# A change to a kernel

A Trainium2 kernel in Tile. Each change is traced through the code before it is run; then its result is given, and at the end why.

## The inputs

From the reference program:

~~~python
kernel_name = 'mk_adj_resnorm_d2_adj_256_068f74'
~~~

The reference program's inputs, by name, type and shape:

~~~text
x: float32 [2708, 256]
adj: float32 [2708, 2708]
L0_gnn_W1: float32 [64, 256]
L0_gnn_W2: float32 [64, 64]
L0_gnn_W3: float32 [64, 256]
L0_gnn_U1: float32 [2, 256, 256]
L0_gnn_U2: float32 [2, 256, 256]
L0_gnn_ln_g: float32 [256]
L0_gnn_ln_b: float32 [256]
L1_gnn_W: float32 [4, 256, 64]
L1_gnn_a: float32 [4, 128, 1]
~~~

## The kernel

This version passes the check below. Parts that the changes do not touch are left out, as marked.

~~~python
from contextlib import ExitStack
import concourse.bass as bass
import concourse.tile as tile
from concourse import mybir
from concourse.masks import make_identity
from concourse._compat import with_exitstack
F32 = mybir.dt.float32
BF16 = mybir.dt.bfloat16
I32 = mybir.dt.int32
AF = mybir.ActivationFunctionType
ALU = mybir.AluOpType
AX = mybir.AxisListType
PSUM = bass.MemoryType.PSUM
P = 128
TOP_P = 0.9
LN_EPS = 1e-5
NEG_SLOPE = 0.2
CHUNK = 512
CHUNKS_0, SORTED_0 = 16, 56
CHUNKS_1, SORTED_1 = 28, 48
SEGS = 7
GUESS = (-15.51493, 1.904322, -0.01908268)
STEP = (0.8376, 6.606, 0.9177, 3.68, 3.28)
JUMP = (0.665, 13.0, 0.2)
NARROW = 26.0
SPEND_BETWEEN, SPEND_1 = 14, (12, 11, 11, 12, 11, 11)
HELD, WAITING = 6, 4
SIDE = 32
LN2 = 0.6931471805599453
Z_LOW, Z_HIGH = 1e-25, 1e30
# ... lines 31 to 47 left out
):
    nc = tc.nc
    N, D = x.shape
    DA = w1T.shape[1]
    STEPS = u1T.shape[0]
    H, _, FO = gat_w.shape
    DC = D // P
    NT = (N + P - 1) // P
    rows = [P] * 16 + [110] * 6
    assert sum(rows) == N and len(rows) == NT
    off = [sum(rows[:t]) for t in range(NT + 1)]
    chunks = [(c, min(CHUNK, N - c)) for c in range(0, N, CHUNK)]
    HT = NT // 2
# ... lines 61 to 67 left out
    const = ctx.enter_context(tc.tile_pool(name="const", bufs=1))
    small = ctx.enter_context(tc.tile_pool(name="small", bufs=4))
    def by_tile(dst, src, nt0=0, nt1=NT):
        t = nt0
        while t < nt1:
            u = t
            while u < nt1 and rows[u] == rows[t]:
                u += 1
            nc.sync.dma_start(
                dst[: rows[t], t - nt0 : u - nt0, :],
                src[off[t] : off[u]].rearrange("(t p) d -> p t d", p=rows[t]),
            )
            t = u
    HALF, PAIRS = D // 2, NT // 2
    xe = const.tile([P, NT, D + 2], F32, name="xe")
    for one in (HALF, D + 1):
        nc.gpsimd.memset(xe[:, :, one : one + 1], 1.0)
    wx = const.tile([P, DC, D + 2 * H], F32, name="wx")
    ident = const.tile([P, P], F32, name="ident")
    make_identity(nc, ident)
    minus_half = const.tile([P, 1], F32, name="minus_half")
    nc.gpsimd.memset(minus_half, -0.5)
    sb, tj, s_src = (const.tile([P, NT, H], F32, name=k) for k in ("sb", "tj", "s_src"))
    kept = ctx.enter_context(tc.tile_pool(name="kept", bufs=1, space=bass.MemoryType.DRAM))
    vd = [kept.tile([P, D], F32, name=f"v_{t}") for t in range(NT)]
    xd = kept.tile([P, NT, D], F32, name="xd")
    bad = const.tile([1, 1], I32, name="bad")
    g_sb = const.tile([P, D], F32, name="g_sb")
    b_sb = const.tile([P, D], F32, name="b_sb")
    LATE = 3
    x_late = const.tile([P, LATE, D], F32, name="x_late")
    engines = {nc.tensor.engine, nc.scalar.engine, nc.vector.engine, nc.gpsimd.engine}
    def load_x(dst):
        step = 4
        for t0 in range(0, NT, step):
            by_tile(dst[:, t0:, 0:D], x, t0, min(t0 + step, NT))
    def layernorm(dst, src, m):
        st = small.tile([P, 6], F32, name="ln_st")
        nc.vector.bn_stats(st[:m], src)
        mv = small.tile([P, 2], F32, name="ln_mv")
        nc.vector.bn_aggr(mv[:m], st[:m])
        ve = small.tile([P, 1], F32, name="ln_ve")
        nc.vector.tensor_scalar(ve[:m], mv[:m, 1:2], LN_EPS, None, op0=ALU.add)
        rs = small.tile([P, 1], F32, name="ln_rs")
# ... lines 112 to 116 left out
    def layernorm_beside(dst, src, m):
        col = {k: small.tile([P, 1], F32, name=f"lb_{k}")[:m] for k in ("nm", "sq", "rs", "nb")}
        nm, sq, rs, nb = col.values()
        nc.scalar.activation(dst, src, AF.Copy, accum_out=sq)
        nc.gpsimd.tensor_scalar(nm, sq, -1.0 / D, None, op0=ALU.mult)
        yield
        nc.scalar.activation(dst, src, AF.Square, bias=nm, accum_out=sq)
        nc.gpsimd.tensor_scalar(sq, sq, 1.0 / D, LN_EPS, op0=ALU.mult, op1=ALU.add)
        nc.gpsimd.tensor_tensor(rs, sq, minus_half[:m], op=ALU.pow)
        nc.gpsimd.tensor_mul(nb, nm, rs)
        yield
        nc.scalar.activation(dst, src, AF.Identity, scale=rs, bias=nb)
    def sources(t, pool, room, queue=nc.sync, src=None):
# ... lines 130 to 134 left out
        xT = pool.tile([P, DC, P], F32, name="xT")
# ... lines 136 to 146 left out
        vt = pool.tile([P, D], F32, name="cs")
# ... lines 148 to 153 left out
    def norms(t, hh, xt):
        m = rows[t]
        yield from layernorm(hh, hh, m)
        nc.gpsimd.tensor_mul(hh, hh, g_sb[:m])
        nc.gpsimd.tensor_add(hh, hh, xt[:m])
        yield
        yield from layernorm(hh, hh, m)
        yield
        yield
    GT = 8
    spans = [list(range(g, min(g + GT, NT))) for g in range(0, NT, GT)]
    GW = GT * rows[0]
    assert all(rows[t] == rows[span[0]] for span in spans for t in span)
    shared = [
        kept.tile([len(span) * H, rows[span[0]]], F32, name=f"shared{g}")
        for g, span in enumerate(spans)
    ]
    line = const.tile([GT * H, P], F32, name="line")
    def share(g, tr):
        span, m = spans[g], rows[spans[g][0]]
        k = len(span) * H
        nc.tensor.transpose(
            tr[:k, 0, :m],
            s_src[:m, span[0] : span[-1] + 1, :].rearrange("p t h -> p (t h)"), ident[:m, :m],
        )
        nc.scalar.activation(line[:k, :m], tr[:k, 0, :m], AF.Exp, scale=1.0 - NEG_SLOPE)
        nc.sync.dma_start(shared[g], line[:k, :m])
    def spread(g, r):
        lines = shared[g].rearrange("(t h) m -> h t m", h=H)
        n = len(spans[g]) * rows[spans[g][0]]
        for k in range(2):
            for h in range(2):
                nc.sync.dma_start(
                    r[k][:, h, :n].rearrange("p (t m) -> p t m", t=len(spans[g])),
                    lines[2 * k + h].partition_broadcast(P),
                )
    first = list(range(GT, NT - LATE)) + list(range(GT)) + list(range(NT - LATE, NT))
    def neighbours(g, j, adjp):
        k = rows[j]
        i0, i1 = off[spans[g][0]], off[spans[g][-1] + 1]
        bar = adjp.tile([P, NT - HT, P], F32, name="blk")
        bar = bar.rearrange("p t d -> p (t d)")[:k, : i1 - i0]
        nc.sync.dma_start(bar, adjT[off[j] : off[j + 1], i0:i1])
        nc.scalar.activation(bar, bar, AF.Sign)
        nc.scalar.activation(bar, bar, AF.Square)
        if j in spans[g]:
            own = bar[:, off[j] - i0 : off[j + 1] - i0]
            nc.vector.tensor_tensor(own, own, ident[:k, :k], op=ALU.max)
        return bar
    def room(pool):
        return [
            pool.tile([P, N], F32, name="e")[:, : 2 * GW].rearrange("p (h i) -> p h i", h=2)
            for _ in range(2)
        ]
    def turned(e, m, n, pool, ps, copy):
        grp = groups[n]
        tr = ps.tile([P, 4, P], F32, name="tr")
        for q, t in enumerate(grp):
            nc.tensor.transpose(
                tr[: rows[t], q, :m], e[:m, off[t] : off[t + 1]], ident[:m, :m]
            )
        eT = pool.tile([P, 4, P], F32, name="eT")
        k = rows[grp[0]]
        copy(eT[:k, : len(grp), :m], tr[:k, : len(grp), :m])
        return eT
    def weigh(acc, ahead, m, value, turn_next, between=None):
        for n, grp in enumerate(groups):
            eT, ahead = ahead, turn_next(n + 1)
            for q, t in enumerate(grp):
                nc.tensor.matmul(
                    acc, eT[: rows[t], q, :m], value(t),
                    start=(t == 0), stop=(t == NT - 1),
                )
            if between:
                between(n)
        return ahead
    def general_layer0():
        with ExitStack() as l0:
            rowp = l0.enter_context(tc.tile_pool(name="rowp", bufs=2))
            w0 = l0.enter_context(tc.tile_pool(name="w0", bufs=1))
            w1_sb = w0.tile([P, DC, DA], F32, name="w1_sb")
            w3_sb = w0.tile([P, DC, DA], F32, name="w3_sb")
            w2_sb = w0.tile([P, DA], F32, name="w2_sb")
            u_sb = w0.tile([P, STEPS, 2, DC, D], F32, name="u_sb")
# ... lines 238 to 246 left out
            NB = 24
            halves = w0.tile([P, NB], F32, name="halves")
            for k in range(NB):
                nc.gpsimd.memset(halves[:, k : k + 1], 2.0 ** (-k))
            keep = l0.enter_context(tc.tile_pool(name="keep", bufs=1))
            ep = l0.enter_context(tc.tile_pool(name="ep", bufs=2))
            wk = l0.enter_context(tc.tile_pool(name="wk", bufs=1))
            tpp = l0.enter_context(tc.tile_pool(name="tpp", bufs=4))
            adjp = l0.enter_context(tc.tile_pool(name="adjp", bufs=2))
            ps_lg = l0.enter_context(tc.tile_pool(name="ps_lg", bufs=2, space=PSUM))
            ps_tr = l0.enter_context(tc.tile_pool(name="ps_tr", bufs=2, space=PSUM))
            ps_ac = l0.enter_context(tc.tile_pool(name="ps_ac", bufs=2, space=PSUM))
            ps_sm = l0.enter_context(tc.tile_pool(name="ps_sm", bufs=2, space=PSUM))
            qT = keep.tile([P, N], F32, name="qT")
            kT = keep.tile([P, N], F32, name="kT")
            xf1 = keep.tile([P, NT, D], F32, name="xf1")
            xa1 = keep.tile([P, NT, D], F32, name="xa1")
            rinv = keep.tile([P, NT], F32, name="rinv")
            def project(s, t, src):
                m = rows[t]
                lo, hi = s * DA, (s + 1) * DA
                tp = ps_sm.tile([P, DC, P], F32, name="sm")
                for c in range(DC):
                    nc.tensor.transpose(tp[:, c, :m], src[:m, c * P : (c + 1) * P], ident[:m, :m])
                xT = rowp.tile([P, DC, P], F32, name="xT")
                nc.scalar.copy(xT[:, :, :m], tp[:, :, :m])
                pj = ps_sm.tile([P, 3, P], F32, name="sm")
# ... lines 274 to 279 left out
                h1 = rowp.tile([P, P], F32, name="h1")
                nc.scalar.copy(h1[lo:hi, :m], pj[lo:hi, 0, :m])
                nc.scalar.copy(kT[lo:hi, off[t] : off[t + 1]], pj[lo:hi, 1, :m])
                nc.tensor.matmul(
                    pj[lo:hi, 2, :m], w2_sb[lo:hi, :], h1[lo:hi, :m], start=True, stop=True
                )
                nc.scalar.copy(qT[lo:hi, off[t] : off[t + 1]], pj[lo:hi, 2, :m])
            def scores(s, t):
                m = rows[t]
                lo, hi = s * DA, (s + 1) * DA
                e = ep.tile([P, N], F32, name="e")
                for c0, w in chunks:
                    lg = ps_lg.tile([P, CHUNK], F32, name="lg")
                    nc.tensor.matmul(
                        lg[:m, :w], qT[lo:hi, off[t] : off[t + 1]], kT[lo:hi, c0 : c0 + w],
                        start=True, stop=True,
                    )
                    nc.scalar.copy(e[:m, c0 : c0 + w], lg[:m, :w])
                nmx = small.tile([P, 1], F32, name="nmx")
                nc.vector.tensor_reduce(nmx[:m], e[:m], axis=AX.X, op=ALU.max, negate=True)
                z = small.tile([P, 1], F32, name="z")
                nc.scalar.activation(e[:m], e[:m], AF.Exp, bias=nmx[:m], accum_out=z[:m])
                tau = small.tile([P, 1], F32, name="tau")
                nc.vector.tensor_scalar(tau[:m], z[:m], TOP_P, None, op0=ALU.mult)
                return e, tau
            def top_p(t, e, tau):
                m = rows[t]
                cand = small.tile([P, 1], F32, name="cand")
                mass = small.tile([P, 1], F32, name="mass")
                hit = small.tile([P, 1], F32, name="hit")
                nc.vector.memset(cand, 2.0 ** (-15 + 8))
                def evaluate():
                    scr = wk.tile([P, N], F32, name="scr")
                    nc.vector.scalar_tensor_tensor(
                        scr[:m], e[:m], cand[:m], e[:m],
                        op0=ALU.is_ge, op1=ALU.mult, accum_out=mass[:m],
                    )
# ... lines 317 to 327 left out
                bits = small.tile([P, NB], F32, name="bits")
# ... lines 329 to 346 left out
                same = wk.tile([P, N], BF16, name="same")
                n_same = small.tile([P, 1], F32, name="n_same")
# ... lines 349 to 352 left out
                ntheta = small.tile([P, 1], F32, name="ntheta")
                nc.vector.tensor_scalar(ntheta[:m], theta[:m], -1.0, None, op0=ALU.mult)
                rth = small.tile([P, 1], F32, name="rth")
                nc.vector.reciprocal(rth[:m], theta[:m])
                above = small.tile([P, 1], F32, name="above")
# ... lines 358 to 360 left out
                need = small.tile([P, 1], F32, name="need")
# ... lines 362 to 364 left out
                count = wk.tile([P, N], F32, name="scr")
# ... lines 366 to 375 left out
                rden = small.tile([P, 1], F32, name="rden")
                nc.vector.reciprocal(rden[:m], mass[:m])
                return rden
            def attend(t, e, rden, cur, dst):
                m = rows[t]
                ac = ps_ac.tile([P, CHUNK], F32, name="ac")
                def turn_next(n):
                    return turned(e, m, n, tpp, ps_tr, nc.scalar.copy) if n < len(groups) else None
                weigh(ac[:m, :D], turn_next(0), m, lambda j: cur[: rows[j], j, 0:D], turn_next)
                nc.scalar.activation(dst, ac[:m, :D], AF.Copy, scale=rden[:m])
            def walk(s, t, dst):
                m = rows[t]
                blk = adjp.tile([P, NT, P], F32, name="blk")
                by_tile(blk[:, :, :m], adjT[:, off[t] : off[t + 1]])
                cur, w = (xe, D + 1) if s == 0 else (xf1, D)
                ac = ps_ac.tile([P, CHUNK], F32, name="ac")
# ... lines 392 to 397 left out
                if s == 0:
                    rsum = small.tile([P, 1], F32, name="rsum")
                    nc.vector.tensor_scalar(rsum[:m], ac[:m, D : D + 1], 1.0, None, op0=ALU.add)
                    nc.vector.reciprocal(r, rsum[:m])
                own = rowp.tile([P, D], F32, name="own")
                nc.vector.tensor_add(own[:m], ac[:m, :D], cur[:m, t, 0:D])
                nc.vector.tensor_scalar(dst, own[:m], r, None, op0=ALU.mult)
            def finish(t, xf2, xa2):
                m = rows[t]
                terms = (xf1[:m, t, :], xa1[:m, t, :], xf2[:m], xa2[:m])
                yT = rowp.tile([P, STEPS * 2 * DC, P], F32, name="yT")
                for n in range(STEPS):
                    tp = ps_sm.tile([P, 2 * DC, P], F32, name="sm")
# ... lines 411 to 417 left out
                zp = ps_ac.tile([P, CHUNK], F32, name="ac")
# ... lines 419 to 425 left out
                hh = rowp.tile([P, D], F32, name="hh")
# ... lines 427 to 434 left out
            for s in range(STEPS):
                cur = xe if s == 0 else xa1
                ahead = scores(s, 0)
                for t in range(NT):
# ... lines 439 to 444 left out
                    else:
                        xf = rowp.tile([P, D], F32, name="xf2")
                        xa = rowp.tile([P, D], F32, name="xa2")
# ... lines 448 to 454 left out
            for t in range(NT):
                for _ in sources(t, rowp, lambda: ps_tr.tile([P, 4, P], F32, name="tr")):
                    pass
    def fast_layer0(ep, adjp):
        l0 = ExitStack()
        heldp, finp, rowp, tpp, w0, keep, sortp, keepb, wk = (
            l0.enter_context(tc.tile_pool(name=name, bufs=bufs))
            for name, bufs in (
                ("heldp", HELD), ("finp", 2), ("rowp", 2), ("tpp", 3), ("w0", 1),
                ("keep", 1), ("sortp", 1), ("keepb", 1), ("wk", 1),
            )
        )
        BW = PAIRS * P
        ps_lg, ps_wk, ps_at, ps_tr = (
            l0.enter_context(tc.tile_pool(name=name, bufs=bufs, space=PSUM))
            for name, bufs in (("ps_lg", 2), ("ps_wk", 1), ("ps_at", 1), ("ps_tr", 1))
        )
        HN = N // 2
# ... lines 473 to 476 left out
        u_sb = w0.tile([P, 2, DC, STEPS, D], F32, name="u_sb")
        wkqk = w0.tile([P, DC, 3, DA], F32, name="wkqk")
        tmp = heldp.tile([P, D], F32, name="xa1")
        w1_raw = tmp[:, 0:P].rearrange("p (c e) -> p c e", c=DC)
        w2_sb = tmp[:DA, P : P + DA]
        w1_sb = heldp.tile([P, D], F32, name="xa1")[:DA].rearrange("p (c d) -> p c d", c=DC)
# ... lines 483 to 486 left out
        xm = keep.tile([P, NT, D], F32, name="xm")
        load_x(xm)
        for s in range(STEPS):
            for k, u in enumerate((u1T, u2T)):
                nc.sync.dma_start(u_sb[:, k, :, s], u[s].rearrange("(c p) e -> p c e", p=P))
        nc.sync.dma_start(g_sb, ln_g.partition_broadcast(P))
        nc.sync.dma_start(b_sb, ln_b.partition_broadcast(P))
        def constant(name, value, width=1, pool=w0):
            c = pool.tile([P, width], F32, name=name)
            nc.gpsimd.memset(c, value)
            return c
# ... lines 498 to 502 left out
        place = w0.tile([P, 8], F32, name="place")
# ... lines 504 to 512 left out
        wants = const.tile([P, NT, SEGS], F32, name="wants")
        haves = const.tile([P, NT, SEGS], F32, name="haves")
        nc.gpsimd.memset(wants, 0.0)
        nc.gpsimd.memset(haves, 0.0)
        ba = keepb.tile([P, NT, D], F32, name="ba")
        qT = keep.tile([P, N], F32, name="qT")
        dram = l0.enter_context(tc.tile_pool(name="dram", bufs=1, space=bass.MemoryType.DRAM))
        c1 = [dram.tile([P, D], F32, name=f"c1_{t}") for t in range(NT)]
        c2 = [dram.tile([P, D], F32, name=f"c2_{t}") for t in range(NT)]
        c3 = {t: dram.tile([P, D], F32, name=f"c3_{t}") for t in range(NT - WAITING)}
        kT = [wk.tile([P, HN], F32, name="junk"), keep.tile([P, HN], F32, name="kT1")]
        rinv = keep.tile([P, NT], F32, name="rinv")
        BLOCKS = ("D11", "S2", "S3", "S1", "D22", "S4")
        mixed = {
            (key, i): dram.tile([P, PAIRS * rows[2 * i]], F32, name=f"{key}_{i}")
            for key in BLOCKS for i in range(PAIRS)
        }
        xmd = dram.tile([P, NT, D], F32, name="xmd")
# ... lines 531 to 537 left out
        def free_bank():
            if walking:
                return ps_lg.tile([P, 2, CHUNK], F32, name="lg")[:, 0].rearrange(
                    "p (a b) -> p a b", a=4
                )
            turns_taken[0] ^= 1
            return ps_wk.tile([P, CHUNK], F32, name=f"walk{turns_taken[0]}").rearrange(
                "p (a b) -> p a b", a=4
            )
        J_PARTS = ((0, 8, P), (8, PAIRS, 110))
        def compact(flat, m):
            return flat[:, : PAIRS * m].rearrange("p (j d) -> p j d", d=m)
        def new_block(m):
            blk = adjp.tile([P, NT - HT, P], F32, name="blk")
            return compact(blk.rearrange("p t d -> p (t d)"), m)
        def fetch(dst, t, odd):
            cols = adjT[:, off[t] : off[t + 1]]
            for j0, j1, k in J_PARTS:
                src = cols[off[2 * j0] : off[2 * j1]].rearrange(
                    "(j two p) d -> two p j d", two=2, p=k
                )
                nc.sync.dma_start(dst[:k, j0:j1, :], src[odd])
        def put(key, i, src):
            to = compact(mixed[key, i], rows[2 * i])
            for j0, j1, k in J_PARTS:
                nc.sync.dma_start(to[:k, j0:j1, :], src[:k, j0:j1, :])
        def get(key, i, dst):
            at = compact(mixed[key, i], rows[2 * i])
            for j0, j1, k in J_PARTS:
                nc.sync.dma_start(dst[:k, j0:j1, :], at[:k, j0:j1, :])
        def mixes():
            pieces_ = ((0, 4, P), (4, 8, P), (8, PAIRS, 110))
            def load(i):
                m = rows[2 * i]
                b11, b21, b22 = (new_block(m) for _ in range(3))
                both = wk.tile([P, 2 * BW], F32, name="scr")
                b12, n = compact(both[:, :BW], m), compact(both[:, BW:], m)
                if i == 0:
                    for b in (b11, b21, b22, b12):
                        nc.gpsimd.memset(b[:, :, 0:1], 0.0)
                for b, t, odd in (
                    (b11, 2 * i, 0), (b21, 2 * i + 1, 0), (b22, 2 * i + 1, 1), (b12, 2 * i, 1)
                ):
                    fetch(b, t, odd)
                return b11, b12, b21, b22, n
# ... lines 583 to 608 left out
        def query_weights():
            tr = free_bank()
            for c in range(DC):
                nc.tensor.transpose(tr[:DA, c, :], w1_raw[:, c, :], ident)
            nc.vector.tensor_copy(w1_sb, tr[:DA, 0:DC, :])
            for c in range(DC):
                tr = free_bank()
                nc.tensor.matmul(
                    tr[:, 0, :DA], w1_sb[:, c, :], w2_sb, start=True, stop=True
                )
                nc.vector.tensor_copy(wkqk[:, c, 1], tr[:, 0, :DA])
# ... lines 620 to 633 left out
        def turn(src, m, tp, copy, xT=None):
            if xT is None:
                xT = rowp.tile([P, DC, P], F32, name="xT")
            for c in range(DC):
                nc.tensor.transpose(
                    tp[:, c, :m], src[:m, c * P : (c + 1) * P], ident[:m, :m]
                )
            copy(xT[:, :, :m], tp[:, 0:DC, :m])
            return xT
        def scores(s, t):
            m = rows[t]
            cols = slice(off[t], off[t + 1])
            e = ep.tile([P, N], F32, name="e")
            halves = e.rearrange("p (h n) -> p h n", h=2)
            zp = small.tile([P, 3], F32, name="zp")
            for n, (c0, w) in enumerate(pieces):
                lg = ps_lg.tile([P, 2, CHUNK], F32, name="lg")
# ... lines 651 to 668 left out
        def new(name, m):
            return small.tile([P, 1], F32, name=name)[:m]
        def tally(t, e, rth, func, name):
            m = rows[t]
            acc = new(name, m)
            junk = wk.tile([P, HN], F32, name="junk").bitcast(BF16)
            nc.scalar.activation(
                junk[:m], e[:m], func, scale=rth, bias=minus1[:m], accum_out=acc
            )
            return acc
# ... lines 679 to 700 left out
            nc.gpsimd.tensor_mul(g, g, pos)
            nc.gpsimd.tensor_scalar(g, g, 1.0 + STEP[0], STEP[3], op0=ALU.add, op1=ALU.min)
            nc.gpsimd.tensor_scalar(g, g, STEP[2], None, op0=ALU.max)
            nc.gpsimd.tensor_tensor(g, g, power[:m], op=ALU.pow)
            nc.gpsimd.tensor_mul(rth1, rth, g)
            sign = tally(t, e, rth1, AF.Sign, "sign")
            yield
            over = tally(t, e, rth1, AF.Relu, "over")
            yield
            return rth1, sign, over
        def bound(t, e, z, tau, rth, sign, over):
            m = rows[t]
            inv, kept, g, hi, huge = (new(k, m) for k in ("inv", "kept", "g", "hi", "huge"))
            nc.vector.tensor_scalar(
                inv, sign, 0.5, N / 2 + 0.5, op0=ALU.mult, op1=ALU.add
            )
            nc.vector.reciprocal(inv, inv)
            nc.vector.scalar_tensor_tensor(
                kept, tau, rth, over, op0=ALU.mult, op1=ALU.subtract
            )
            nc.vector.tensor_scalar(g, kept, -JUMP[0], JUMP[1], op0=ALU.mult, op1=ALU.add)
            nc.vector.tensor_scalar(g, g, inv, 1.0 + JUMP[0], op0=ALU.mult, op1=ALU.add)
            nc.vector.tensor_scalar(g, g, JUMP[2], None, op0=ALU.max)
            nc.vector.reciprocal(hi, rth)
            nc.vector.scalar_tensor_tensor(hi, hi, g, g, op0=ALU.mult, op1=ALU.mult)
            nc.vector.tensor_scalar(huge, kept, NARROW, 1e38, op0=ALU.is_lt, op1=ALU.mult)
            nc.vector.tensor_add(hi, hi, huge)
            low, rest = new("low", m), new("rest", m)
            scr = wk.tile([P, N], F32, name="scr")
            nc.vector.scalar_tensor_tensor(
                scr[:m], e[:m], hi, e[:m], op0=ALU.is_lt, op1=ALU.mult, accum_out=low
            )
            nc.vector.tensor_sub(rest, low, z)
            nc.vector.tensor_add(rest, rest, tau)
            return scr, rest
        def candidates(s, t, src):
            m = rows[t]
            size = -(-N // parts[s])
            cand = sortp.tile([P, CHUNKS_1, 8], F32, name="cand")[:m, : parts[s]]
            for n in range(parts[s]):
                if n == parts[s] // 2:
                    yield
                nc.vector.max(cand[:, n, :], src[:m, n * size : min(N, (n + 1) * size)])
            return cand
        def settle(s, t, e, cand, tau):
            m = rows[t]
            want = sorted_[s]
            _, nxt, most, above, left = (f[:m, t : t + 1] for f in facts[s])
            nc.vector.tensor_reduce(most, cand[:, :, 7], axis=AX.X, op=ALU.max)
            flat = cand.rearrange("p n k -> p (n k)")
            work = sortp.tile([P, CHUNKS_1 * 8], F32, name="work")[:m, : parts[s] * 8]
            top = sortp.tile([P, SORTED_0], F32, name="top")[:m, :want]
            for k in range(0, want, 8):
                nc.vector.max(top[:, k : k + 8], work if k else flat)
                if k + 8 < want:
                    nc.vector.match_replace(work, top[:, k : k + 8], work if k else flat, 0.0)
            sums = sortp.tile([P, SORTED_0], F32, name="sums")[:m, :want]
            nc.vector.tensor_tensor_scan(sums, top, top, 0.0, op0=ALU.add, op1=ALU.max)
            nc.vector.scalar_tensor_tensor(
                sums, sums, tau, top, op0=ALU.subtract, op1=ALU.is_ge, accum_out=left
            )
            nc.vector.tensor_tensor_reduce(
                sums, sums, top, 1.0, 0.0, op0=ALU.mult, op1=ALU.max, accum_out=nxt
            )
            nc.vector.tensor_scalar(
                sums, top, nxt, None, op0=ALU.is_gt, op1=ALU.add, accum_out=above
            )
            key = e
            if s:
                yield
                need = new("need", m)
                upto = small.tile([P, SEGS], F32, name="upto")[:m]
                nc.vector.tensor_add(need, above, left)
                nc.vector.tensor_scalar(
                    need, need, -1.0, float(want), op0=ALU.mult, op1=ALU.add
                )
                nc.vector.tensor_scalar(work, flat, nxt, None, op0=ALU.is_equal)
                nc.vector.tensor_reduce(
                    haves[:m, t], work.rearrange("p (s k) -> p s k", s=SEGS),
                    axis=AX.X, op=ALU.add,
                )
                nc.vector.tensor_tensor_scan(
                    upto, haves[:m, t], haves[:m, t], 0.0, op0=ALU.add, op1=ALU.max
                )
                nc.vector.tensor_sub(upto, haves[:m, t], upto)
                nc.vector.tensor_scalar(wants[:m, t], upto, need, None, op0=ALU.add)
                few = sortp.tile([P, SEGS, 8], F32, name="few")[:m]
                none = sortp.tile([P, SEGS, 8], F32, name="none")[:m]
                nc.vector.tensor_tensor(
                    few, place[:m].unsqueeze(1).to_broadcast([m, SEGS, 8]),
                    wants[:m, t].unsqueeze(2).to_broadcast([m, SEGS, 8]), op=ALU.is_lt,
                )
                nc.vector.tensor_scalar(none, few, -1.0, None, op0=ALU.add)
                nc.vector.scalar_tensor_tensor(
                    few, few, nxt, none, op0=ALU.mult, op1=ALU.add
                )
                yield
                key = wk.tile([P, N], F32, name="scr")
                for k in range(SEGS):
                    cut = slice(k * seg, min(N, (k + 1) * seg))
                    nc.vector.match_replace(key[:m, cut], few[:, k, :], e[:m, cut], 3e38)
            yield
            den, rden = new("den", m), new("rden", m)
            nc.vector.scalar_tensor_tensor(
                e[:m], key[:m], nxt, e[:m], op0=ALU.is_gt, op1=ALU.mult, accum_out=den
            )
            nc.vector.reciprocal(rden, den)
            return rden
        def search(s, t):
            e, z, tau = yield from scores(s, t)
            if s:
                seen = yield from survey(t, e, z, tau)
                src, rest = bound(t, e, z, tau, *seen)
            else:
                src, rest = e, tau
            yield
            cand = yield from candidates(s, t, src)
            yield
            ready[t] = e, (yield from settle(s, t, e, cand, rest))
        def halves_of(t, m):
            return xe[:m, t, :].rearrange("p (h c) -> p h c", h=2)[:, :, 0:HALF]
        second = slice(HALF + 1, D + 1)
        flat = xm.rearrange("p t d -> p (t d)")
        t3 = flat[:, : PAIRS * HALF].rearrange("p (j c) -> p j c", c=HALF)
        t2, t4 = (
            flat[:, k * PAIRS * HALF : (k + 1) * PAIRS * HALF].rearrange("p (j c) -> p j c", c=HALF)
            for k in (1, 2)
        )
        fourth = flat[:, 3 * PAIRS * HALF :]
        def operand(odd, cols, j0, j1):
            return xe[:, 2 * j0 : 2 * j1, :].rearrange("p (j two) c -> p j two c", two=2)[
                :, :, odd, cols
            ]
        def blend(name, j0, j1, k):
            b11, b12 = operand(0, slice(0, HALF), j0, j1)[:k], operand(0, second, j0, j1)[:k]
            b21, b22 = operand(1, slice(0, HALF), j0, j1)[:k], operand(1, second, j0, j1)[:k]
            u3, u2, u4 = t3[:k, j0:j1], t2[:k, j0:j1], t4[:k, j0:j1]
            if name == "T3":
                nc.vector.tensor_sub(u3, b22, b12)
            elif name == "T2":
                nc.vector.tensor_add(u2, u3, b11)
            elif name == "T1":
                nc.gpsimd.tensor_sub(b12, b12, b11)
            else:
                nc.gpsimd.tensor_sub(u4, b21, u2)
        MOVING = {
            "B11": lambda j, k, w: xe[:k, 2 * j, 0:w],
            "B21": lambda j, k, w: xe[:k, 2 * j + 1, 0:w],
            "B22": lambda j, k, w: xe[:k, 2 * j + 1, second],
            "T1": lambda j, k, w: xe[:k, 2 * j, HALF + 1 : HALF + 1 + w],
            "T2": lambda j, k, w: t2[:k, j, :],
            "T3": lambda j, k, w: t3[:k, j, :],
            "T4": lambda j, k, w: t4[:k, j, :],
        }
        PHASES = (
            ("D11", "B11", 0, True), ("S2", "T2", 1, True), ("A12", "B21", 0, False),
            ("S3", "T3", 1, False), ("S1", "T1", 0, True), ("D22", "T4", 1, True),
            ("S4", "B22", 0, False),
        )
        def walks():
            queue = [(s, i, n) for s in range(STEPS) for i in range(PAIRS) for n in range(7)]
            def load(s, i, n):
                if (s * PAIRS * 7 + i * 7 + n) % 4 == 3:
                    blk = compact(fourth, rows[2 * i])
                else:
                    blk = new_block(rows[2 * i])
                key = PHASES[n][0]
                if key == "A12":
                    fetch(blk, 2 * i, 1)
                else:
                    get(key, i, blk)
                return blk
            def beside(s, t):
                m = rows[t]
                if s and t >= NT - LATE:
                    ca = x_late[:, t - NT + LATE, :]
                    nc.gpsimd.memset(ca[:, 0:1], 0.0)
                else:
                    ca = finp.tile([P, D], F32, name="ca", bufs=4)
                if not s:
                    nc.sync.dma_start(ca[:m], c1[t][:m])
                    return ca, None
                cb = finp.tile([P, D], F32, name="cb")
                nc.sync.dma_start(ca[:m], x[off[t] : off[t + 1], :])
                nc.sync.dma_start(cb[:m], c2[t][:m])
                if t in c3:
                    assert t in stored
                    held[t] = finp.tile([P, D], F32, name="cc")
                    nc.sync.dma_start(held[t][:m], c3[t][:m])
                return ca, cb
            AHEAD = 3
            blocks = [load(*queue[at]) for at in range(AHEAD)]
            walking.append(True)
            yield
            for at, (s, i, n) in enumerate(queue):
                a, b = 2 * i, 2 * i + 1
                m = rows[a]
                _, name, bank, start = PHASES[n]
                while s and (owing & {(t, 0) for t in (NT - 2, NT - 1)} or (n and blending)):
                    yield True
                blk = blocks.pop(0)
                if at + AHEAD < len(queue):
                    blocks.append(load(*queue[at + AHEAD]))
                if n == 0:
                    use = {}
                    xa, xb = (rowp.tile([P, D], F32, name="xw", bufs=4) for _ in range(2))
                if start:
                    use[bank] = ps_wk.tile([P, CHUNK], F32, name=f"walk{(bank + i) % 2}")
                if n == (3 if s else 0):
                    aside = {t: beside(s, t) for t in (a, b)}
                w = HALF + 1 if s == 0 and n in (0, 2, 4) else HALF
                ac = use[bank][:m, :w]
                for j in range(PAIRS):
                    k = rows[2 * j]
                    nc.tensor.matmul(
                        ac, blk[:k, j, :], MOVING[name](j, k, w),
                        start=start and j == 0, stop=j == PAIRS - 1, skip_group_check=True,
                    )
                    if j == PAIRS - 1:
                        left = ac[:, :HALF]
                        if n == 0:
                            nc.scalar.copy(p1[:m], left)
                        elif n == 1:
                            nc.vector.tensor_add(y1[:m], left, p1[:m])
                        elif n == 2:
                            nc.scalar.copy(xa[:m, :HALF], left)
                        elif n == 3:
                            nc.vector.tensor_add(y2[:m], left, p1[:m])
                        elif n == 4:
                            nc.vector.tensor_add(xb[:m, HALF:], left, y2[:m])
                        elif n == 5:
                            nc.vector.tensor_add(xb[:m, :HALF], left, y2[:m])
                        else:
                            nc.vector.tensor_add(xa[:m, HALF:], left, y1[:m])
                        if s == 0 and n in (2, 4):
                            t = a if n == 2 else b
                            nc.vector.reciprocal(rinv[:m, t : t + 1], ac[:, HALF : HALF + 1])
                        if (s, i) == (0, PAIRS - 1):
                            if n in (2, 4, 6):
                                return_rows(n)
                            for t, xw, h in {
                                2: ((a, xa, 0),), 5: ((b, xb, 0),), 6: ((b, xb, 1), (a, xa, 1))
                            }.get(n, ()):
                                owing.add((t, h))
                                doing.append(last_rows(t, xw[:m], aside[t][0], h))
                                next(doing[-1])
                            if n == 6:
                                blending.append(True)
                                doing.append(reblend())
                        else:
                            for t, xw, last in ((b, xb, 5), (a, xa, 6)):
                                if n == last:
                                    doing.append((after_walk0, finish)[s](t, xw[:m], *aside[t]))
                                    next(doing[-1])
                    yield
            walked.append(True)
        def return_rows(n):
            assert len(rows_kept) == NT - 2
            odd, cols = {2: (None, slice(0, HALF)), 4: (0, second), 6: (1, second)}[n]
            src = slice(0, HALF) if n == 2 else slice(HALF, D)
            for t0, t1, k in ((0, 16, P), (16, NT - 2, 110)):
                dst, rows_ = xe[:k, t0:t1, cols], xmd[:k, t0:t1, src]
                if odd is not None:
                    dst, rows_ = (
                        v.rearrange("p (j two) c -> p j two c", two=2)[:, :, odd]
                        for v in (dst, rows_)
                    )
                nc.sync.dma_start(dst, rows_)
        def reblend():
            for name in ("T3", "T2"):
                blend(name, *J_PARTS[0])
            while owing:
                yield
            for name in ("T3", "T2"):
                blend(name, *J_PARTS[1])
            for name in ("T1", "T4"):
                for part in J_PARTS:
                    blend(name, *part)
            blending.clear()
        def after_walk0(t, xw, ca, _):
            m = rows[t]
            yield
            nc.gpsimd.tensor_scalar(xw, xw, rinv[:m, t : t + 1], None, op0=ALU.mult)
            nc.gpsimd.tensor_add(xw, xw, ca[:m])
            nc.gpsimd.dma_start(xmd[:m, t], xw)
            rows_kept.append(t)
        def last_rows(t, xw, ca, h):
            m, cols = rows[t], slice(h * HALF, (h + 1) * HALF)
            yield
            nc.gpsimd.tensor_scalar(
                xw[:, cols], xw[:, cols], rinv[:m, t : t + 1], None, op0=ALU.mult
            )
            nc.gpsimd.tensor_add(halves_of(t, m)[:, h, :], xw[:, cols], ca[:m, cols])
            owing.remove((t, h))
        pair = []
        def after_attention0(t, xa):
            m = rows[t]
            yield
            if t % 2 == 0:
                pair[:] = [rowp.tile([P, DC, 2 * P], F32, name="xT2", bufs=1)]
            both = pair[0]
            xT = both[:, :, m * (t % 2) : m * (t % 2 + 1)]
            tp = free_bank()
            turn(xa, m, tp, nc.scalar.copy, xT)
            yield
            if t % 2:
                pj = free_bank().rearrange("p a b -> p (a b)")
                project(1, off[t - 1], 2 * m, pj, both, nc.scalar.copy, nc.scalar.copy)
                yield
            terms2(t, xT)
        def terms1(t, xT):
            m = rows[t]
            cy = free_bank().rearrange("p a b -> p (a b)")
            for c in range(DC):
                nc.tensor.matmul(
                    cy[:m], xT[:, c, :], u_sb[:, 0, c].rearrange("p s e -> p (s e)"),
                    start=(c == 0), stop=(c == DC - 1),
                )
            cs = rowp.tile([P, D], F32, name="cs")
            nc.scalar.copy(cs[:m], cy[:m, 0:D])
            nc.scalar.copy(
                halves_of(t, m), cy[:m, D : 2 * D].rearrange("p (h c) -> p h c", h=2)
            )
            nc.gpsimd.dma_start(c1[t][:m], cs[:m])
        def terms2(t, xT):
            m = rows[t]
            cy = free_bank().rearrange("p a b -> p (a b)")
            for c in range(DC):
                nc.tensor.matmul(
                    cy[:m], xT[:, c, :m], u_sb[:, 1, c].rearrange("p s e -> p (s e)"),
                    start=(c == 0), stop=(c == DC - 1),
                )
            cs = rowp.tile([P, D], F32, name="cs")
            nc.scalar.copy(cs[:m], cy[:m, 0:D])
            nc.scalar.copy(ba[:m, t, :], cy[:m, D : 2 * D])
            nc.gpsimd.dma_start(c2[t][:m], cs[:m])
        def finish(t, xw, ca, cb):
            m = rows[t]
            yield
            nc.scalar.activation(xw, xw, AF.Copy, scale=rinv[:m, t : t + 1])
            while t not in held or (t >= NT - LATE and not walked):
                yield
            late = t >= NT - LATE
            xt = xe[:m, t, 0:D] if late else lines[t % len(lines)][:m]
            nc.gpsimd.tensor_add(xt, ca[:m], cb[:m])
            nc.gpsimd.tensor_add(xt, xt, xw)
            nc.gpsimd.tensor_add(xt, xt, held.pop(t)[:m])
            nc.gpsimd.tensor_add(ca[:m], ca[:m], b_sb[:m])
            if not late:
                yield
                yield from norms(t, xt, ca)
                yield from sources(t, rowp, free_bank, src=xt)
                nc.sync.dma_start(xd[:m, t], xt)
        going, doing, stored, owing = [], [], set(), set()
        early, walked, blending, begun, rows_kept = [], [], [], [], []
        ready, held = {}, {}
        stream, mixing = walks(), mixes()
        owed = [0]
        def advance(parts):
            for g in list(parts):
                if next(g, parts) is parts:
                    parts.remove(g)
        def slot(spend, begin=None):
            advance(going)
            if begin and begin[1] < NT:
                going.append(search(*begin))
                next(going[-1])
            advance(doing)
            if begun:
# ... lines 1070 to 1075 left out
        def step(s, cur, spend):
            turned_first = None
            for t in range(NT):
                m = rows[t]
                e, rden = ready[t]
                ac = ps_at.tile([P, CHUNK], F32, name="att")
# ... lines 1082 to 1088 left out
                def between(n):
                    last = n == len(groups) - 1
                    if last:
                        xa = heldp.tile([P, D], F32, name="xa1")
                        nc.scalar.activation(xa[:m], ac[:m, :D], AF.Copy, scale=rden)
                        if s and t in c3:
                            nc.gpsimd.dma_start(c3[t][:m], xa[:m])
                            stored.add(t)
                        elif s:
                            held[t] = xa
                        else:
                            doing.append(after_attention0(t, xa))
# ... lines 1101 to 1110 left out
                def turn_next(n):
                    u = t + n // len(groups)
                    if u == NT:
                        return None
                    return turned(ready[u][0], rows[u], n % len(groups), tpp, ps_tr, nc.scalar.copy)
# ... lines 1116 to 1120 left out
        def layer1_weights():
            tmp = wk.tile([P, N], F32, name="scr")
# ... lines 1123 to 1125 left out
            for c in range(DC):
                nc.sync.dma_start(
                    wg[:, c], gat_w[:, c * P : (c + 1) * P, :].rearrange("h p o -> p h o")
                )
            nc.sync.dma_start(
                ga.rearrange("p h o -> p (h o)"),
                gat_a.rearrange("h o u -> (h o u)").partition_broadcast(P),
# ... lines 1133 to 1144 left out
        def turn_x(grp):
            k = rows[grp[0]]
            w, c0 = k * len(grp), off[grp[0]]
            tp = ps_lg.tile([P, 2, CHUNK], F32, name="lg")
            for c in range(DC):
# ... lines 1150 to 1157 left out
        with tc.manual_schedule(engines=engines):
# ... lines 1159 to 1170 left out
            for n in range(10):
                slot(0, (0, n // 4) if n in (0, 4, 9) else None)
                for t in range(n * NT // 10, (n + 1) * NT // 10):
                    terms1(t, x_turned[:, :, off[t] : off[t + 1]])
            layer1_weights()
            begun.append(True)
# ... lines 1177 to 1188 left out
        def verdict(room):
            good = small.tile([P, 2, NT], F32, name="good")
            for s, r in enumerate(sorted_):
                z, nxt, most, above, left = facts[s]
                ok, more = good[:, s, :], small.tile([P, NT], F32, name="more")
# ... lines 1194 to 1228 left out
            total = small.tile([P, 1], F32, name="total")
# ... lines 1230 to 1241 left out
    def layer1(ep, adjp, r=None, verdict=None, early=()):
        l1 = ExitStack()
        DEEP = 3
        pp, rp, *pj, keep, keep_first = (
            l1.enter_context(tc.tile_pool(name=name, bufs=bufs))
# ... lines 1247 to 1251 left out
        ps_u = l1.enter_context(tc.tile_pool(name="ps_u", bufs=2, space=PSUM))
        ps_v = [
            [
                l1.enter_context(tc.tile_pool(name=f"ps_v{k}{c}", bufs=1, space=PSUM))
# ... lines 1256 to 1259 left out
        def bank(k, c):
            return ps_v[k][c].tile([P, CHUNK], F32, name=f"acc{k}_{c}")
        v = {}
        for t in reversed(first):
            v[t] = (keep_first if t in first[:4] else keep).tile([P, H, FO], F32, name=f"v{t}")
        def aux():
            return ps_u.tile([P, H, P], F32, name="aux")
        def settle(g, t, val, den, u, last):
            m = rows[t]
            cols = slice(off[t] - off[spans[g][0]], off[t + 1] - off[spans[g][0]])
            for q in range(2):
                nc.tensor.transpose(u[:m, q, :], val[:, q, cols], ident)
            nc.tensor.transpose(u[:m, 2, :], den[:, cols], ident)
            rden = small.tile([P, H], F32, name="rden")
# ... lines 1274 to 1276 left out
            res = pp.tile([P, H, FO], F32, name="res", bufs=5)
# ... lines 1278 to 1291 left out
            o = pp.tile([P, D], F32, name="o")[:m]
            if last:
                st = small.tile([P, 6], F32, name="ln_st")[:m]
                mv = small.tile([P, 2], F32, name="ln_mv")[:m]
                ve, rs, nb = (small.tile([P, 1], F32, name=f"ln_{k}")[:m] for k in ("ve", "rs", "nb"))
# ... lines 1297 to 1302 left out
                nc.scalar.activation(o, flat, AF.Identity, scale=rs, bias=nb)
                nc.sync.dma_start(out[off[t] : off[t + 1], :], o)
                return
            yield from layernorm_beside(o, flat, m)
            yield
            nc.scalar.dma_start(out[off[t] : off[t + 1], :], o)
        fast = r is not None
        if r is None:
# ... lines 1311 to 1318 left out
        for span in spans:
            gw = off[span[-1] + 1] - off[span[0]]
            cuts.append([(c, min(CHUNK, gw - c)) for c in range(0, gw, CHUNK)])
        targets, masks, probs, acc = {0: r}, {}, {}, {}
        def mask(n):
            if n < len(order):
                g, _, j = order[n]
                if g == 0:
                    (nc.sync if n < DEEP else nc.scalar).dma_start(
                        v[j][: rows[j]].rearrange("p h o -> p (h o)"), vd[j][: rows[j]]
                    )
                masks[n] = early[n] if n < len(early) else neighbours(g, j, adjp)
        def weights(n):
            if n < len(order):
                g, _, j = order[n]
                k, gw = rows[j], off[spans[g][-1] + 1] - off[spans[g][0]]
                probs[n] = [pj[n % DEEP].tile([P, GW], F32, name=f"pt{h}") for h in range(H)]
                bar = masks.pop(n)
                for h, pt in enumerate(probs[n]):
                    nc.vector.scalar_tensor_tensor(
                        pt[:k, :gw], targets[g][h // 2][:k, h % 2, :gw], tj[:k, j, h : h + 1],
                        bar, op0=ALU.max, op1=ALU.mult,
                    )
        def values(n, heads):
            g, at, j = order[n]
            k, at = rows[j], dict(start=(at == 0), stop=(at == NT - 1), skip_group_check=True)
            for c, (c0, w) in enumerate(cuts[g]):
                for h in heads:
                    for o in range(0, FO, SIDE):
                        to = h % 2 * FO + o
                        nc.tensor.matmul(
                            acc[h // 2][c][to : to + SIDE, :w],
                            v[j][:k, h, o : o + SIDE], probs[n][h][:k, c0 : c0 + w], **at,
                        )
        def denominators(n):
            g, at, j = order[n]
            k, at = rows[j], dict(start=(at == 0), stop=(at == NT - 1), skip_group_check=True)
            for c, (c0, w) in enumerate(cuts[g]):
                for h in range(H):
                    nc.tensor.matmul(
                        acc[2][c][h * SIDE : (h + 1) * SIDE, :w],
                        sb[:k, j, h : h + 1].to_broadcast([k, SIDE]),
                        probs[n][h][:k, c0 : c0 + w], **at,
                    )
            del probs[n]
        def prepared(t):
# ... lines 1365 to 1367 left out
            h2 = pp.tile([P, D], F32, name="h2", bufs=LATE)[:m]
            for src, dst in ((hh, h2), (h2, hh)):
# ... lines 1370 to 1372 left out
                st = small.tile([P, 6], F32, name="ln_st")[:m]
                mv = small.tile([P, 2], F32, name="ln_mv")[:m]
                ve, rs, nb = (small.tile([P, 1], F32, name=f"ln_{k}")[:m] for k in ("ve", "rs", "nb"))
# ... lines 1376 to 1392 left out
        def beside(g, i):
# ... lines 1394 to 1401 left out
            if fast and (g, i) == (0, 12):
                nc.gpsimd.memset(xe[:, 0 : NT - LATE, 0:1], 0.0)
                for t0, t1 in ((0, 16), (16, NT - LATE)):
                    nc.sync.dma_start(
                        xe[: rows[t0], t0:t1, 0:D], xd[: rows[t0], t0:t1, :]
                    )
# ... lines 1408 to 1410 left out
            if i == NT // 2 and g + 1 < len(spans):
# ... lines 1412 to 1414 left out
                else:
                    targets[g + 1] = [rp.tile([P, 2, GW], F32, name=f"r{q}") for q in range(2)]
# ... lines 1417 to 1421 left out
        for n in range(0, len(order), 2):
# ... lines 1423 to 1432 left out
            if last:
                val = pp.tile([P, 2, GW], F32, name="val", bufs=1)
                den = pp.tile([P, GW], F32, name="den", bufs=1)
# ... lines 1436 to 1464 left out
    with ExitStack() as both:
        adjp = both.enter_context(tc.tile_pool(name="adjp", bufs=3))
        ep = both.enter_context(tc.tile_pool(name="ep", bufs=3))
# ... lines 1468 to 1471 left out
    with tc.If(flag > 0):
        general_layer0()
        with ExitStack() as again:
            adjp = again.enter_context(tc.tile_pool(name="adjp", bufs=3))
            ep = again.enter_context(tc.tile_pool(name="ep", bufs=3))
            layer1(ep, adjp)
_ARGS = [
# ... lines 1479 to 1491 left out
_OUT = ((2708, 256), "float32")
def kernel(**inputs):
# ... lines 1494 to 1500 left out
    for name, source, order in _ARGS:
# ... lines 1502 to 1504 left out
        args.append(
            nc.dram_tensor(
# ... lines 1507 to 1511 left out
    args.append(nc.dram_tensor("out_0_dram", shape, dt, kind="ExternalOutput").ap())
# ... lines 1513 to 1517 left out
~~~

## The check

Each version is built for the chip and then run in the instruction-level simulator with its race detector on. The run must end, and the outputs must be finite and agree with the reference within bounds. A version can fail by a data race, a semaphore race, a deadlock, NaN or inf, wrong values, a read of memory that it has not written, or a refusal by the build. The simulator fills memory that was never written with NaN and refuses most reads of bytes that still belong to an earlier tile. Tile gives a tile its slot at its first write; tiles of one tag take their slots in the order in which the code first writes them, while other ready work may be reordered; a deadlock over slots is found when the kernel is built.

## Change 1, to the kernel above

~~~diff
--- before.py
+++ after.py
@@ -878,15 +878,15 @@
                 else:
                     ca = finp.tile([P, D], F32, name="ca", bufs=4)
                 if not s:
-                    nc.sync.dma_start(ca[:m], c1[t][:m])
+                    nc.gpsimd.dma_start(ca[:m], c1[t][:m])
                     return ca, None
                 cb = finp.tile([P, D], F32, name="cb")
-                nc.sync.dma_start(ca[:m], x[off[t] : off[t + 1], :])
-                nc.sync.dma_start(cb[:m], c2[t][:m])
+                nc.gpsimd.dma_start(ca[:m], x[off[t] : off[t + 1], :])
+                nc.gpsimd.dma_start(cb[:m], c2[t][:m])
                 if t in c3:
                     assert t in stored
                     held[t] = finp.tile([P, D], F32, name="cc")
-                    nc.sync.dma_start(held[t][:m], c3[t][:m])
+                    nc.gpsimd.dma_start(held[t][:m], c3[t][:m])
                 return ca, cb
             AHEAD = 3
             blocks = [load(*queue[at]) for at in range(AHEAD)]
~~~

### Trace

1. The single hunk is in `beside` inside `walks`. Four loads move from `nc.sync` to `nc.gpsimd`: `ca` from `c1[t]` (s=0), `ca` from `x`, `cb` from `c2[t]`, and `held[t]` (tag `cc`) from `c3[t]`. Tags touched are `ca` (bufs=4), `cb` and `cc` (pool `finp`, bufs=2), plus the const tile `x_late`. Shapes, dtypes and indices are unchanged.

2. Legality of the operands. All four are F32 to F32 copies between DRAM and SBUF, no PSUM, no transpose. The Trainium skill's "DMA: Bandwidth & Descriptors" page describes DMAs issued from GpSimd as the software path for plain and indirect copies. The kernel already issues `nc.gpsimd.dma_start(c2[t][:m], cs[:m])`. Legal.

3. Data ordering. Could a load now read `c1`, `c2` or `c3` before the store has landed? Stores and loads are now on one queue, and two DMAs on a queue are not ordered by that. The DRAM tiles are tracked tiles of pool `dram`, so the load gets a semaphore wait on the store. `assert t in stored` holds for `c3` as before, since the trace order is unchanged. No race comes from this.

4. What differs is the scheduling. The fast path is traced under `with tc.manual_schedule(engines=engines)`, with `engines = {nc.tensor.engine, nc.scalar.engine, nc.vector.engine, nc.gpsimd.engine}`. Sync is absent from that set: a sync load can be held back until its slot frees. A GpSimd load stands at its place in the written order, and everything written after it on GpSimd comes behind it. The question for each tag: are all readers of the tile being displaced written before the new load?

5. Tag `ca`, s=0. NT=22, PAIRS=11. Pair i takes two tiles at n=0; the four slots hold pairs i-1 and i-2. `after_walk0` starts at n=5 (b) and n=6 (a) and reads `ca` on its next advance. Pair 2 at n=0 displaces pair 0, whose reads lie about a full pair earlier (7 phases of 11 yields, 77 trips). At the last s=0 pair, `last_rows` reads at the next advance. Closed, as far as the partly hidden `slot` shows.

6. Tag `ca`, s=1, taken at n=3. Pair i displaces pair i-2; between its n=6 and this n=3 lie 10 phases, 110 trips, at 11 to 14 trips a slot about 8 to 10 advances. The last read, `nc.gpsimd.tensor_add(hh, hh, xt[:m])` in `norms`, comes a few advances in; the yields of `layernorm` are left out. Tiles t=19, 20, 21 use `x_late` and need no slot. Nothing is shown to block.

7. Tag `cb`, two slots, two tiles per pair, s=1. Pair 1 (t=2,3) displaces pair 0 (t=0,1). `finish` reads it in `nc.gpsimd.tensor_add(xt, ca[:m], cb[:m])` once past its while loop. For t in `c3` (t=0..17) `held[t]` was set by `beside`, so the read is at the first advance. Three phases (33 trips) lie before the next n=3. A middle pair, i=5 (t=10,11), behaves alike.

8. Last trips. NT-WAITING=18, NT-LATE=19. Pair 9 is t=18,19; its `beside` at n=3 fills both `cb` slots. `finish(19)` then meets `while t not in held or (t >= NT - LATE and not walked): yield`. `walked.append(True)` runs only after the whole queue, past pair 10, n=6. So the only reader of `cb` of t=19 is written after the walk ends.

9. Pair 10, n=3: `aside = {t: beside(s, t) for t in (a, b)}` writes `cb` for t=20 and t=21. Two slots hold t=18 and t=19, so t=21 needs the slot of t=19. Could it take another? No: `cb = finp.tile([P, D], F32, name="cb")` has no override and `("finp", 2)` sets two. The load of t=21 waits for the release of t=19; that release needs GpSimd's `tensor_add` in `finish(19)`; that add is behind the load in GpSimd's fixed order. A cycle.

10. Does the original escape this? Its `cb` load is on sync, outside the ordered set, so it can follow the release while GpSimd goes on to `finish(19)`. The s=1 walk does not read `cb`, so matmuls are not held. That escape is gone now.

11. Tag `cc`: only t<18 allocate it, and `held.pop(t)` reads it with `cb`. No block there.

12. Weighing: the `cb` cycle follows from trace order alone and holds on every schedule that keeps GpSimd in written order. It is met when slots are assigned, at build, before any run. `slot` and `step` are partly left out but cannot put `walked` before pair 10's n=3. The forecast is a deadlock over the `cb` slots.

Verdict before the run: it deadlocks (chance of passing: 6 in 100).

### Result

The version deadlocked.

~~~text
DeadlockException: Deadlock detected!
Tile cb_12136 (needed by I-12138, InstDMACopy from kernel.py::885) is waiting for a slot of tag 'cb' (without tag= or offset=, a tile's tag is its name) of pool 'finp' (bufs=2); all of that tag's slots are held by cb_11770, cb_12132.
Tile blk_12410 (needed by I-12411, InstDMACopy from kernel.py::196) is waiting for a slot of tag 'blk' (without tag= or offset=, a tile's tag is its name) of pool 'adjp' (bufs=3); all of that tag's slots are held by blk_12128, blk_12301, blk_12305.
If the tiles on a line above must be live at the same time, raise bufs= for their tag or give some of them another tag.
  line 1513, in kernel: with _tile.TileContext(nc) as tc:
~~~

## Trying a fix

Steps 8 and 9 hold: cb_12136 is t=21's tile, loaded on line 885; cb_12132 is t=20's and cb_11770 t=19's. The blk line follows from the stall. Only that load must leave GpSimd's order; a third slot would cost SBUF whose total is not printed.

~~~diff
--- before.py
+++ after.py
@@ -883,5 +883,5 @@
                 cb = finp.tile([P, D], F32, name="cb")
                 nc.gpsimd.dma_start(ca[:m], x[off[t] : off[t + 1], :])
-                nc.gpsimd.dma_start(cb[:m], c2[t][:m])
+                (nc.sync if t == NT - 1 else nc.gpsimd).dma_start(cb[:m], c2[t][:m])
                 if t in c3:
                     assert t in stored
~~~

Sync can hold t=21's load until `finish(19)` has read its `cb`, while GpSimd runs on. The load of t=20 already found a slot in the failing build, and no `beside` call follows t=21, so the moved `ca` and `cc` loads should bring no second cycle. No bytes are added. What remains is a race or deadlock in left-out lines of the tail, which the first stop hid; the untouched kernel passed there with this load on sync. Chance of passing: 88 in 100.

The patched version passed the check.

The run confirms that with t=21's `cb` load on sync the cycle is gone, and that the other moved loads and the `blk` wait bring no deadlock; it was not run on a chip. The patch cures the fault and gives up the move for one row tile of `cb`. A third `cb` slot, at the `finp.tile` line, would also break this cycle.

## Why change 1 failed

Under a fixed engine order, a load that finds no free slot on its engine may not be written before the work on that engine which every release of a slot for it needs. Here t=21's load stood before the add in `finish(19)`, and t=20's tile held the other slot. This comes from the code and the message. Before the change, `nc.sync.dma_start(cb[:m], c2[t][:m])` was on a queue outside `engines`, so it could be ordered after the add in `finish`, and two slots sufficed.

On a chip. The build stops while the instructions are being ordered, so no program exists and nothing reaches a chip.

The trace in hindsight. The forecast was right. Steps 8 and 9 decided it, and they hold. Recounted: 77 trips in step 5, 10 phases and 110 trips in step 6, 33 trips in step 7, and bounds 18 and 19 in step 8 all stand. Step 6's "about 8 to 10 advances" is a guess, since `slot`, which spends the trips, is partly left out, and step 5 leans on it too. The pass of the patched version settles that tags `ca` and `cc` cause no deadlock with their loads on GpSimd, and neither does `cb` up to t=20. The trace did not foresee the `blk` line.

To carry over. When a load moves from a queue outside the manual schedule to an engine inside it, count for each tag the earlier tiles whose release needs work written on that engine after the new load, deferred generators included. The load deadlocks if that count reaches `bufs`. A later reader on another engine counts if it depends on such work or on the new load itself.
